# A change to a kernel

A Trainium2 kernel in raw Bass. Each change is traced through the code before it is run; then its result is given, and at the end why.

## The inputs

From the reference program:

~~~python
kernel_name = 'mk_decoder_postln_d1_seqx_r4_331bc4'
~~~

The reference program's inputs, by name, type and shape:

~~~text
x: float32 [16, 112, 1024]
ctx_4096: float32 [16, 375, 1024]
L0_attn_Wqkv: float32 [1024, 768]
L0_attn_bqkv: float32 [768]
L0_attn_Wo: float32 [256, 1024]
L0_attn_bo: float32 [1024]
L0_xattn_Wq: float32 [1024, 1024]
L0_xattn_bq: float32 [1024]
L0_xattn_Wk: float32 [1024, 1024]
L0_xattn_bk: float32 [1024]
L0_ffn_gate_qweight: int32 [128, 2752]
L0_ffn_gate_scales: float32 [8, 2752]
L0_ffn_gate_qzeros: int32 [8, 344]
L0_ffn_gate_g_idx: int32 [1024]
L0_ffn_up_qweight: int32 [128, 2752]
L0_ffn_up_scales: float32 [8, 2752]
L0_ffn_up_qzeros: int32 [8, 344]
L0_ffn_up_g_idx: int32 [1024]
L0_ffn_down_qweight: int32 [344, 1024]
L0_ffn_down_scales: float32 [21, 1024]
L0_ffn_down_qzeros: int32 [21, 128]
L0_ffn_down_g_idx: int32 [2752]
~~~

## The kernel

This version passes the check below. Parts that the changes do not touch are left out, as marked.

~~~python
from contextlib import ExitStack
import numpy as np
import concourse.bass as bass
from concourse import mybir
F32 = mybir.dt.float32
F16 = mybir.dt.float16
BF16 = mybir.dt.bfloat16
I32 = mybir.dt.int32
U32 = mybir.dt.uint32
ALU = mybir.AluOpType
ACT = mybir.ActivationFunctionType
AX = mybir.AxisListType
RMAX = bass.bass_isa.ReduceOp.max
P = 128
EPS = 1e-5
PASSES = ((0, 0), (0, 1), (1, 0))
def decoder_layer(nc, t_in, out):
    x_d, ctx_d = t_in["x"], t_in["ctx_4096"]
    NB, S, D = x_d.shape
    CTX = ctx_d.shape[1]
# ... lines 21 to 24 left out
    KC = D // P
    HC = HD // P
    GB = 4
    NG = NB // GB
    TG = GB * S
    NT = NB * S
    NI = -(-FF // P)
    FP = NI * P
# ... lines 33 to 35 left out
    CP = [min(P, CTX - c * P) for c in range(-(-CTX // P))]
    CC = len(CP)
    XS = 1024.0
# ... lines 39 to 48 left out
    with ExitStack() as ctx:
        def sem(name):
            return ctx.enter_context(nc.semaphore(name))
# ... lines 52 to 55 left out
        def carve(byte, shape, dt):
            size = {F32: 4, I32: 4, U32: 4, F16: 2, BF16: 2}[dt]
            n = int(np.prod(shape)) * size
            assert byte % 4 == 0 and n % 4 == 0 and byte + n <= ARENA, (byte, n)
            v = arena[:, byte // 4:(byte + n) // 4]
            if dt is not F32:
                v = v.bitcast(dt)
            if len(shape) == 2:
                v = v.rearrange("p (a b) -> p a b", b=shape[1])
            elif len(shape) == 3:
                v = v.rearrange("p (a b c) -> p a b c", b=shape[1], c=shape[2])
            elif len(shape) == 4:
                v = v.rearrange("p (a b c d) -> p a b c d", b=shape[1], c=shape[2], d=shape[3])
            return v
        at_x2t = 0
        at_tab = at_x2t + KC * NT * 4
        at_rest = at_tab + 4 * 2 * D + 2 * FP + 2 * 2 * D
# ... lines 73 to 77 left out
        at_ctx = at_m + KC * D * 4
        at_ctxt = at_ctx + 3 * CC * D * 4
        at_pt3 = at_ctxt + KC * CTX * 4
        at_ub = at_pt3 + CC * S * 4
# ... lines 82 to 84 left out
        sel = [carve(at_tab + m * 4 * P, [2, P], BF16) for m in range(2)]
        tabc = [carve(at_tab + 8 * P + s * 8 * P, [2, 2 * P], BF16) for s in range(2)]
        selc = carve(at_tab + 24 * P, [P], BF16)
# ... lines 88 to 99 stand in the diff
        acc_u = carve(at_ctxt, [D], F32)
        part = carve(at_ctxt + 4 * D, [D], F32)
# ... lines 102 to 112 left out
        xs = carve(at_ctx, [GB, D], F32)
        v_sb = carve(at_ctx + GB * D * 4, [GB, HD], F32)
        bo_b = carve(at_ctx + (GB + 1) * D * 4, [D], F32)
        vb_b = carve(at_ctx + (GB + 2) * D * 4, [HD], F32)
        xr = carve(at_ctxt, [2, D], F32)
# ... lines 118 to 126 stand in the diff
        at_tmp = at_ctx + (GB + 2) * D * 4 + HD * 4
        idx_b = carve(at_tmp, [2, D], BF16)
        idx_w = carve(at_tmp + 4 * D, [FF], BF16)
        assert at_tmp + 4 * D + 2 * FF <= at_ctxt
# ... lines 131 to 170 left out
        ident = sb("ident", [P, P], F32)
        ones = sb("ones", [P, 1], F32)
        ident_h = sb("ident_f16", [P, P], F16)
        sp_ = sb("logits", [P, CTX + 1], F32)
        small = sb("small", [P, 192], F32)
        used = [0]
        def col(name, n=1):
            used[0] += n
            return small[:, used[0] - n:used[0]]
        bqk = col("bqk", 2 * HC)
        mx1, nm1, rs1, rc1 = col("mx1", GB), col("nm1", GB), col("rs1", GB), col("rc1", GB)
        st, mv, ve, rstd, mhalf = col("st", 12), col("mv", 2), col("ve"), col("rstd"), col("mhalf")
        bqc, bkc, v2, v2s, c0 = col("bqc", KC), col("bkc", KC), col("v2", KC), col("v2s", KC), col("c0")
        rr, nm3, rs3, rc3 = col("rr", GB), col("nm3"), col("rs3", GB), col("rc3", GB)
        amx, amr, pw, fac = col("amx", 3), col("amr", 3), col("pw", 4), col("fac", 3)
        inv_g, sc_u, inv_d, ghu = col("inv_g"), col("sc_u"), col("inv_d"), col("ghu")
        rowid, nib, four = col("rowid", 1), col("nib", 1), col("masks", KC)
        row8, row21, rq, rsg, rex, rfac = [col(a, n) for a, n in (
            ("row_mod_groups", 1), ("row_mod_down_groups", 1), ("row_int", 3), ("row_sign", 2), ("row_exponent", 2),
# ... lines 190 to 195 stand in the diff
        xmx, xmr, pwx, fx, abv, pwb, fo, ko, kq = [col(a) for a in ("xmx", "xmr", "pwx", "fx", "abv", "pwb", "fo", "ko", "kq")]
# ... lines 197 to 202 stand in the diff
        CT_ACT, CT_DVE = (0, 1, 2, 3, 4, 6), (5, 7)
        NA, ND = len(CT_ACT), len(CT_DVE)
        LOW = 1e-25
# ... lines 206 to 212 left out
        s_xt = sem("xT_in_psum"); s_xh = sem("xT_hi_ready"); s_xl = sem("xT_lo_ready")
# ... lines 214 to 216 left out
        s_xm = sem("x_max_ready"); s_xr1 = sem("x_max_all"); s_xf1 = sem("x_factor_step")
        s_gf = sem("group_factor_step"); s_ko = sem("output_factor")
# ... lines 219 to 226 stand in the diff
        s_ml = sem("m_lo_ready"); s_gl = sem("g_lo_ready"); s_ih = sem("f16_identity"); s_seen2 = sem("wait_seen")
        s_ube = sem("u_rows_copied")
# ... lines 229 to 241 left out
        s_cx = [sem(f"ctx_chunk{c}_in") for c in range(CC)]
        s_ct = sem("ctxT_in_psum"); s_cta = sem("ctxT_even_copied"); s_ctd = sem("ctxT_odd_copied")
        s_g = sem("g_in_psum"); s_ge = sem("g_copied"); s_re = sem("row_term_ready")
# ... lines 245 to 262 left out
        def rows(ap, n):
            return ap[bass.ds(n * S, S), :]
        x_rows = x_d.rearrange("b s d -> (b s) d")
        NLN = 2 * NB
        NGATHER = 3 * NI - 1
        def down_no(i):
            if isinstance(i, int) and i >= NI - 2:
                return NGATHER - NI + i
            return 3 * i + 4
# ... lines 272 to 278 stand in the diff
            for b in range(GB):
                n = g * GB + b
                yield b, n, (lambda k, b=b: has or b + k < GB)
        def wd_parts(i):
            if isinstance(i, int):
                return [wd[:, i, l, :] for l in range(2)]
            return [wd[:, bass.ds(i, 1), l, :].rearrange("p o c -> p (o c)") for l in range(2)]
        T = {}
        @block.vector
        def _(dve):
# ... lines 289 to 316 left out
            def x_max(g):
                for b in range(GB):
                    dve.wait_ge(s_xs[b], 16 * g + 16)
                dve.tensor_reduce(xmx[0:S, :], xs[0:S, :, :].rearrange("p b d -> p (b d)"), AX.X, ALU.max,
                                  apply_absolute_value=True).then_inc(s_xm, 1)
            def x_factor(g):
                k = [0]
                def step(ins):
                    ins.then_inc(s_xf1, 1)
                    k[0] += 1
                    dve.wait_ge(s_xf1, 4 * g + k[0])
# ... lines 328 to 332 left out
            def group_factors(g):
                k = [0]
                def step(ins):
                    ins.then_inc(s_gf, 1)
                    k[0] += 1
                    dve.wait_ge(s_gf, 5 * g + k[0])
# ... lines 339 to 343 left out
            def self_attention(g, more, beside=()):
# ... lines 345 to 358 left out
                dve.reciprocal(rc1[0:S, :], rs1[0:S, :]).then_inc(s_rc, 1)
# ... lines 360 to 394 left out
            def step(ins):
                ins.then_inc(s_t, 1)
                steps[0] += 1
                dve.wait_ge(s_t, steps[0])
            def table_rows():
                dve.wait_ge(s_tin[0], 144)
                for m in range(3):
                    step(dve.tensor_reduce(amx[:, m:m + 1], s_all[:, at_fl[m]:at_fl[m + 1]], AX.X, ALU.max,
                                           apply_absolute_value=True))
# ... lines 404 to 473 left out
            def w_step(ins):
                ins.then_inc(s_wf1, 1)
# ... lines 476 to 483 left out
            def wo_split():
                dve.wait_ge(s_wo, 16)
                dve.tensor_reduce(wmx[:, 2:3], wo.rearrange("p c n -> p (c n)"), AX.X, ALU.max,
                                  apply_absolute_value=True).then_inc(s_wm, 1)
# ... lines 488 to 497 left out
            for h, landed in enumerate((s_w0, s_w1)):
# ... lines 499 to 502 left out
                dve.tensor_reduce(wmx[:, h:h + 1], wqkv[:, h * KC // 2:(h + 1) * KC // 2, :].rearrange("p c f -> p (c f)"),
                                  AX.X, ALU.max, apply_absolute_value=True).then_inc(s_wm, 1)
# ... lines 505 to 532 left out
            def row_term(n, b):
                dve.wait_ge(s_xr3[b % 2], slot_fills(n, b))
                dve.wait_ge(s_yout[b % 2], 16 * NB // 2 + slot_fills(n, b))
                if not known(n, 2):
                    dve.wait_ge(s_x2t, 2 * (n - 1))
                dve.tensor_tensor_reduce(yo[0:S, b % 2, :], xr3[0:S, b % 2, :], u_b[0:S, :], 1.0, 0.0,
                                         ALU.mult, ALU.add, rr[0:S, b:b + 1]).then_inc(s_re, 1)
            def softmax_in(n, b):
                dve.wait_ge(s_re, n + 1)
                dve.tensor_scalar(rr[0:S, b:b + 1], rr[0:S, b:b + 1], c0[0:S, :], D ** -0.5, ALU.add,
# ... lines 543 to 549 stand in the diff
            def context_t(n):
# ... lines 551 to 582 stand in the diff
                for c in range(CC):
                    ins = dve.scalar_tensor_tensor(pt3[0:CP[c], 1, c, :], bk[4][0:CP[c], c * P:c * P + S], XS,
                                                   pt3[0:CP[c], 0, c, :], ALU.mult, ALU.subtract)
                ins.then_inc(s_pl, 1)
            def x2t_lo(n):
                for j in range(2):
                    dve.wait_ge(s_hi, 2 * n + j + 1)
                    dve.scalar_tensor_tensor(x2t[:, 1, 4 * j:4 * j + 4, bass.ds(n * S, S)],
                                             bk[j][:, 0:TG].rearrange("p (a t) -> p a t", a=4), XS,
                                             x2t[:, 0, 4 * j:4 * j + 4, bass.ds(n * S, S)],
                                             ALU.mult, ALU.subtract).then_inc(s_lo, 1)
            def add_attended(n, b):
                y = yo[0:S, b % 2, :]
# ... lines 596 to 602 stand in the diff
                    cols = slice(h * HALF, (h + 1) * HALF)
                    dve.wait_ge(s_at, 2 * n + h + 1)
                    dve.scalar_tensor_tensor(y[:, cols], bk[6 + h][0:S, :], rc3[0:S, b:b + 1],
                                             xr3[0:S, b % 2, cols], ALU.mult, ALU.add).then_inc(s_y3, 1)
            def normalise(n, b):
                y = yo[0:S, b % 2, :]
                norm_stats(y, NB + n, s_y3, 2 * n + 1)
                norm_apply(y, NB + n, s_n)
            def cross_attention(g, more):
                for b, n, has in batches(g, more):
                    softmax_in(n, b)
# ... lines 614 to 624 stand in the diff
                        row_term(n + 1, (b + 1) % GB)
                    if has(2):
                        context_lo(n + 2, (b + 2) % GB, 0)
                        context_lo(n + 2, (b + 2) % GB, 1)
                    if not known(n, 1):
                        x2t_lo(n - 1)
                    if has(2):
                        context_lo(n + 2, (b + 2) % GB, 2)
            k = [0]
            def factor_step(ins):
                ins.then_inc(s_fs, 1)
                k[0] += 1
                dve.wait_ge(s_fs, k[0])
            def largest_of_m(lo, hi, to):
# ... lines 639 to 660 stand in the diff
            dve.tensor_reduce(mag[:, 1:2], v2, AX.X, ALU.max, apply_absolute_value=True).then_inc(s_mm, 1)
            dve.wait_ge(s_mf, 1)
            factor_step(dve.tensor_scalar(magr[:, 0:1], magr[:, 0:1], LOW, None, ALU.max))
            factor_step(dve.scalar_tensor_tensor(magr[:, 1:2], magr[:, 0:1], 1024.0, magr[:, 1:2], ALU.mult, ALU.add))
            factor_step(dve.tensor_scalar(pwg.bitcast(I32), magr.bitcast(I32), 0x7F800000, None, ALU.bitwise_and))
            factor_step(dve.reciprocal(mag, pwg))
            factor_step(dve.tensor_scalar(fm, mag[:, 0:1], 2.0 ** 14, None, ALU.mult))
            FM = k[0]
            factor_step(dve.tensor_scalar(kg, pwg[:, 0:1], mag[:, 1:2], 1 / XS, ALU.mult, ALU.mult))
# ... lines 670 to 677 stand in the diff
                                         ALU.subtract).then_inc(s_ml, 1)
# ... lines 679 to 684 stand in the diff
            row_term(0, 0)
            cross_attention(0, True)
            with dve.Fori(1, NG - 1) as g:
                cross_attention(g, True)
            cross_attention(NG - 1, False)
            normalise(NB - 1, (NB - 1) % 2)
            def dequant(q, kind, s, e):
                w = wbuf[kind]
                if kind < 2:
# ... lines 694 to 697 left out
                    dve.tensor_tensor(w.bitcast(U32).rearrange("p (j n) -> p j n", j=8),
                                      qw[s][kind].unsqueeze(1).to_broadcast([P, 8, P]),
                                      four.bitcast(U32).unsqueeze(2).to_broadcast([P, 8, P]),
                                      ALU.bitwise_and).then_inc(s_dq, 1)
                else:
                    dve.wait_ge(s_qd, 16 * (e + 1))
                    dve.tensor_scalar(w.bitcast(U32), w.bitcast(U32), nib.bitcast(U32), 15,
                                      ALU.logical_shift_right, ALU.bitwise_and).then_inc(s_dq, 1)
# ... lines 706 to 767 left out
        def _(pool):
            pool.memset(ident[:], 1.0).then_inc(s_cc, 1)
            pool.memset(mhalf, -0.5).then_inc(s_const, 1)
            pool.iota(rowid.bitcast(I32), pattern=[[0, 1]], base=0, channel_multiplier=1).then_inc(s_const, 1)
# ... lines 772 to 776 left out
            pool.tensor_copy(ident_h[:], ident[:]).then_inc(s_ih, 1)
# ... lines 778 to 780 left out
            def x_largest(g):
                pool.wait_ge(s_xm, g + 1)
                pool.sem_inc(s_seen2, 1)
                pool.partition_all_reduce(xmr, xmx, P, RMAX).then_inc(s_xr1, 1)
# ... lines 785 to 798 left out
            pool.partition_all_reduce(wmr[:, 0:2], wmx[:, 0:2], P, RMAX).then_inc(s_wr, 1)
            pool.wait_ge(s_wm, 3)
            pool.partition_all_reduce(wmr[:, 2:3], wmx[:, 2:3], P, RMAX).then_inc(s_wr, 1)
# ... lines 802 to 806 left out
            pool.partition_all_reduce(amr, amx, P, RMAX).then_inc(s_amx, 1)
# ... lines 808 to 818 left out
            def m_chunk(e, i):
                m = 2 * e + i
                pool.wait_ge(s_wq[i], 16 * (e + 1))
                pool.tensor_tensor(part.rearrange("p (c x) -> p c x", c=KC), wq[i],
                                   bkc.unsqueeze(2).to_broadcast([P, KC, P]), ALU.mult).then_inc(s_uc, 1)
                for k, w in enumerate((D // 2, D // 4, D // 8)):
                    pool.wait_ge(s_uc, 4 * m + k + 1)
                    to = part[:, 0:w] if w > P else acc_u[:, bass.ds(m * P, P)]
                    pool.tensor_tensor(to, part[:, 0:w], part[:, w:2 * w], ALU.add).then_inc(s_uc, 1)
                pool.wait_ge(s_uc, 4 * m + 4)
                pool.tensor_tensor(part, wk[:, bass.ds(m, 1), :].rearrange("p o d -> p (o d)"),
                                   bqc[:, bass.ds(m, 1)].to_broadcast([P, D]), ALU.mult).then_inc(s_pu, 1)
# ... lines 831 to 837 left out
            def g_lo(k, y, q):
                t = slice(q * 2 * S, (q + 1) * 2 * S)
                pool.wait_ge(s_ge, k + 1)
                pool.tensor_tensor(gtp[:, 1, y, t], g_f, gtp[:, 0, y, t], ALU.subtract).then_inc(s_gl, 1)
            def cross_attention(g, more):
                for b, n, has in batches(g, more):
                    if not known(n, 1):
                        inverse_std(NB + n - 1, S)
# ... lines 846 to 853 stand in the diff
                g_lo(y, y, 0)
            cross_attention(0, True)
            with pool.Fori(1, NG - 1) as g:
                cross_attention(g, True)
            cross_attention(NG - 1, False)
            inverse_std(2 * NB - 1, S)
# ... lines 860 to 880 left out
        def _(act):
            act.sem_inc(s_me, 2)
            def x_hi(g, places):
                for k in places:
                    act.wait_ge(s_xt, KC * g + k + 1)
                    act.activation(xtp[:, 0, KC - 1 - k, :], bk[xt_bank[k % 4]][:, 0:TG], ACT.Identity, scale=fx).then_inc(s_xh, 1)
            def self_attention(g, more):
# ... lines 888 to 892 left out
                if known(g, 1):
                    act.wait_ge(s_wf1, T["fwo"])
                    for c in range(HC):
                        act.activation(wop[:, c, 0, :], wo[:, c, :], ACT.Identity, scale=fww[:, 1:2]).then_inc(s_woh, 1)
# ... lines 897 to 903 left out
                for c in range(HC):
                    act.wait_ge(s_o, HC * g + c + 1)
                    act.activation(otp[:, 0, c, :], bk[3 - c][:, 0:TG], ACT.Identity, scale=fo).then_inc(s_oh, 1)
# ... lines 907 to 911 left out
            for k in range(KC):
# ... lines 913 to 915 left out
                act.activation(wqp[:, c, 0, :], wqkv[:, c, :], ACT.Identity, scale=fww[:, 0:1]).then_inc(s_wph, 1)
# ... lines 917 to 922 left out
            def m_chunk(e, i, more):
                act.wait_ge(s_m, 2 * e + i + 1)
                if more:
                    act.wait_ge(s_uc, 4 * (2 * e + i) + 1)
                    act.dma_start(wq[i], wq_v[:, :, bass.ds((2 * e + 2 + i) * P, P)]).then_inc(s_wq[i], 16)
                act.activation(m32[:, bass.ds(2 * e + i, 1), :].rearrange("p a b -> p (a b)"),
                               psum[:, i * 1024:(i + 1) * 1024], ACT.Identity).then_inc(s_me, 1)
            def x1t_hi(m, b, bank):
                for j in range(2):
                    act.wait_ge(s_x1t, 2 * m + j + 1)
                    act.activation(xtp[:, 0, 4 * j:4 * j + 4, b * S:(b + 1) * S],
                                   bk[bank + j][:, 0:TG].rearrange("p (a t) -> p a t", a=4),
                                   ACT.Identity, scale=XS).then_inc(s_x1h, 1)
            def g_out(k, y, q):
                act.wait_ge(s_g, k + 1)
                act.activation(gtp[:, 0, y, q * 2 * S:(q + 1) * 2 * S], bk[2 + y % 2][:, 0:2 * S], ACT.Identity,
                               scale=kg, bias=v2s[:, y:y + 1])
                if not known(k, 1):
                    act.wait_ge(s_gl, k)
                act.activation(g_f, bk[2 + y % 2][:, 0:2 * S], ACT.Identity, scale=kg,
                               bias=v2s[:, y:y + 1]).then_inc(s_ge, 1)
            def context_t(n, chunks):
                for c in chunks:
                    act.wait_ge(s_ct, KC * n + c + 1)
# ... lines 947 to 957 stand in the diff
                    act.activation(x2t[:, 0, 4 * j:4 * j + 4, bass.ds(n * S, S)],
                                   bk[j][:, 0:TG].rearrange("p (a t) -> p a t", a=4),
                                   ACT.Identity, scale=XS).then_inc(s_hi, 1)
            def probs_hi(n):
                act.wait_ge(s_pt3, n + 1)
                for c in range(CC):
                    ins = act.activation(pt3[0:CP[c], 0, c, :], bk[4][0:CP[c], c * P:c * P + S], ACT.Identity, scale=XS)
                ins.then_inc(s_ph, 1)
# ... lines 966 to 997 left out
            for i in range(2):
                act.wait_ge(s_yout[i], 16 * (NB // 2 + 1))
# ... lines 1000 to 1013 left out
            for c in reversed(range(KC)):
                if c < KC - 2:
                    act.wait_ge(s_ml, KC - 2 - c)
                act.activation(mp[:, c, 0, :], m32[:, c, :], ACT.Identity, scale=fm).then_inc(s_mh, 1)
# ... lines 1018 to 1038 left out
            def hidden(i, t):
# ... lines 1040 to 1043 left out
                act.activation(g_act[0:n, :], bk[t % 2][0:n, 0:TG], ACT.Silu, scale=inv_g[0:n, :]).then_inc(s_si, 1)
# ... lines 1045 to 1071 left out
        def _(pe):
            def transposed_rows(g, places):
                for k in places:
# ... lines 1075 to 1082 left out
                    mm.then_inc(s_xt, 1)
# ... lines 1084 to 1155 left out
            def x1_transposed(m, b, bank):
                pe.wait_ge(s_xs3[b % 2], 8 * (m - b % 2) + 16)
                for j in range(2):
                    for a in range(4):
                        mm = pe.transpose(bk[bank + j][:, a * S:(a + 1) * S],
                                          xs3[0:S, b % 2, (4 * j + a) * P:(4 * j + a + 1) * P], ident[0:S, 0:S])
                    mm.then_inc(s_x1t, 1)
            def m_chunk(e, i):
                pe.wait_ge(s_wq[i], 16 * (e + 1))
                pe.wait_ge(s_me, 2 * e + i + 1)
                for h in range(2):
# ... lines 1167 to 1179 stand in the diff
            pe.wait_ge(s_pv, 5)
            pe.wait_ge(s_pu, 2 * KC)
            for y in range(KC):
                pe.matmul(bk[6][:, y:y + 1], acc_v[:, y * P:(y + 1) * P], ones[:], start=True, stop=True)
            pe.matmul(bk[6][0:S, KC:KC + 1], pc[:, 0:1].to_broadcast([P, S]), ones[:], start=True, stop=True).then_inc(s_v2, 1)
            pe.wait_ge(s_uc, 4 * KC)
            for h in range(2):
                mm = pe.matmul(psum[0:S, 2048 + h * HALF:2048 + (h + 1) * HALF], ones[:].to_broadcast([P, S]),
# ... lines 1188 to 1193 left out
            def context_t(n, b, chunks=range(KC)):
                if chunks[0] == 0:
                    pe.wait_ge(s_cl, CC * (n + 1))
                for c in chunks:
                    if c == 2 and known(n, 1):
                        pe.wait_ge(s_v2e, 1)
                    elif c == 2 and not known(n, 2):
                        pe.wait_ge(s_y3, 2 * (n - 1))
                    if c == 0 and not known(n, 2):
                        pe.wait_ge(s_lo, 2 * (n - 1) - 1)
                    if c in (4, 5, 6, 7):
# ... lines 1205 to 1227 left out
            def attended(n, b):
                pe.wait_ge(s_pl, n + 1)
                for h in range(2):
                    product(bk[6 + h][0:S, :], [(pt3[0:CP[r], w, r, :], cxp[b % 2][0:CP[r], a, r, h * HALF:(h + 1) * HALF])
                                                for r in range(CC) for w, a in PASSES]).then_inc(s_at, 1)
            def x2_transposed(n, b):
                pe.wait_ge(s_n, NB + n + 1)
# ... lines 1235 to 1239 left out
            def cross_attention(g, more):
                for b, n, has in batches(g, more):
                    if known(n, 1):
                        context_t_out(0)
                    else:
                        pe.wait_ge(s_x1l, 2 * (n + GB) if more else 2 * NB)
                    logits(n, b)
                    if has(2):
                        pe.wait_ge(s_ge, KC + 4 * n - 1)
                        g_chunk(4 * (b % 2), 1 - b // 2)
                    if has(1):
                        context_t(n + 1, (b + 1) % GB, range(KC // 2))
                    if has(2):
                        pe.wait_ge(s_ge, KC + 4 * n)
                        g_chunk(4 * (b % 2) + 1, 1 - b // 2)
                    if has(1):
                        context_t(n + 1, (b + 1) % GB, range(KC // 2, KC))
                    probs_t(n)
                    if has(2):
                        pe.wait_ge(s_ge, KC + 4 * n + 1)
                        g_chunk(4 * (b % 2) + 2, 1 - b // 2)
# ... lines 1261 to 1266 stand in the diff
                        pe.wait_ge(s_ge, KC + 4 * n + 2)
                        g_chunk(4 * (b % 2) + 3, 1 - b // 2)
                    if not known(n, 1):
                        if not known(n, 2):
# ... lines 1271 to 1275 left out
            for c in reversed(range(KC)):
                pe.wait_ge(s_ml, KC - c)
                for y in range(2):
                    for w, a in PASSES:
                        mm = pe.matmul(bk[2 + y][:, 0:2 * S], mp[:, c, w, y * P:(y + 1) * P], xtp[:, a, c, 0:2 * S],
                                       start=(c == KC - 1 and (w, a) == PASSES[0]),
# ... lines 1282 to 1287 stand in the diff
            pe.wait_ge(s_ube, 1)
            cross_attention(0, True)
            with pe.Fori(1, NG - 1) as g:
                cross_attention(g, True)
            cross_attention(NG - 1, False)
            def free_banks(q):
                if not isinstance(q, int) or q > 0:
                    pe.wait_ge(s_wf, q)
            def gather_strips(q, pieces):
                free_banks(q)
                for j in range(8):
# ... lines 1299 to 1301 left out
                    for m, table, lo, hi in pieces:
                        to, of = out, table[rows_, m, :]
                        if hi - lo < P:
                            to = out.rearrange("p (h c) -> p h c", h=2)[:, :, lo:hi]
                            of = of.rearrange("p (h c) -> p h c", h=2)[:, :, 0:hi - lo]
# ... lines 1307 to 1343 left out
            pe.wait_ge(s_y3, 2 * NB)
# ... lines 1345 to 1347 left out
            pe.wait_ge(s_lo, 2 * (NB - 1) + 1)
            x2_transposed(NB - 1, 1)
            gather_gu(1, 1, 0, 0)
            pe.wait_ge(s_lo, 2 * NB + 1)
# ... lines 1352 to 1376 left out
        def _(sp):
# ... lines 1378 to 1407 left out
            def load_group(g):
                sp.wait_ge(s_xt, KC * g)
# ... lines 1410 to 1424 left out
            for m in range(2):
                sp.dma_start(idx_d[m * D:(m + 1) * D].rearrange("(p c) -> p c", p=P),
                             x_bf[0][:, m * KC:(m + 1) * KC]).then_inc(s_ixo, 16)
            sp.dma_start(idx_d[2 * D:].rearrange("(p c) -> p c", p=64), x_bf[1][0:64, 0:NX[1]]).then_inc(s_ixo, 16)
            self_attention(NG - 2, False, True)
            sp.wait_ge(s_ixo, 48)
# ... lines 1431 to 1442 left out
            for m in range(2):
                sp.dma_start(tabr_d[m, 3 * GU:, :].rearrange("g n -> (g n)").rearrange("(p c) -> p c", p=64),
# ... lines 1445 to 1463 stand in the diff
            def load_rows(m, b):
# ... lines 1465 to 1470 stand in the diff
                    sp.dma_start(cx[:, c, :], ctx_rows[bass.ds(base, P), :]).then_inc(s_cx[c], 16)
                    return
                even = CP[c] // 16 * 16
                sp.dma_start(cx[0:even, c, :], ctx_rows[bass.ds(base, even), :]).then_inc(s_cx[c], 16)
# ... lines 1475 to 1484 stand in the diff
            sp.dma_start(tab_d[0:3 * GD, :], dtab_d[0:3 * GD, :]).then_inc(s_tin[2], 16)
# ... lines 1486 to 1493 stand in the diff
                load_rows(m, m % 2)
            next_ctx(2)
            def cross_attention(g, loop):
                for b in range(GB):
                    n = g * GB + b
                    if loop or n + 2 < NB:
# ... lines 1500 to 1506 left out
                    if known(n, NB) and n == NB - 1:
                        sp.wait_ge(s_l, NB)
                        load_chunk(0, 0, P)
                        load_chunk(1, 1, P)
                    sp.wait_ge(s_n, NB + n + 1)
                    sp.dma_start(rows(x2_d, n), yo[0:S, b % 2, :]).then_inc(s_yout[b % 2], 16)
            def load_chunk(i, s, w):
                for m, name in enumerate(("gate", "up")):
                    to = qw[s][m][:, 0:w] if w == P else qw[s][0][:, m * w:(m + 1) * w]
                    sp.dma_start(to, t_in[f"L0_ffn_{name}_qweight"][:, bass.ds(i * P, w)].bitcast(
                        U32)).then_inc(s_qw[s], 16)
                for r in range(4):
                    for lo, hi in ((0, 3 * GU), (3 * GU, 4 * GU)):
                        at = 0 if lo == 0 else P
                        sp.dma_start(tabc[s][32 * r + lo:32 * r + hi, :, at:at + w],
                                     tabr_d[:, lo:hi, bass.ds(i * P, w)].rearrange("m g c -> g m c")).then_inc(s_tc[s], 16)
# ... lines 1523 to 1526 left out
            def load_down(i, w):
                rows8 = t_in["L0_ffn_down_qweight"][bass.ds(i * (P // 8), w // 8), :]
                sp.dma_start(wbuf[2].bitcast(I32)[0:w, :], rows8.unsqueeze(1).to_broadcast([w // 8, 8, D])).then_inc(s_qd, 16)
                sp.dma_start(selc, seld_d[bass.ds(i, 1)].rearrange("o q c -> q (o c)")).then_inc(s_sc, 16)
# ... lines 1531 to 1557 left out
            sp.wait_ge(s_yout[(NB - 1) % 2], 16 * (NB + 1))
            sp.wait_ge(s_lo, 2 * NB + 1)
# ... lines 1560 to 1573 left out
            def load_tile(tile, s):
                sp.dma_start(ht[s].rearrange("p i l c -> p (i l c)"),
                             h_d[bass.ds(tile, 1)].rearrange("o p i l c -> p (o i l c)")).then_inc(s_ht[s], 16)
            def load_x2(tile, s):
                sp.dma_start(xf[s], x2_d[bass.ds(tile * P, P), :]).then_inc(s_xf[s], 16)
# ... lines 1579 to 1582 left out
            def down_tile(tile, s, more):
# ... lines 1584 to 1589 left out
                sp.dma_start(out_rows[bass.ds(tile * P, P), :], yf[s]).then_inc(s_fin[s], 16)
# ... lines 1591 to 1600 left out
def kernel(**inputs):
# ... lines 1602 to 1607 left out
    for name in _INS:
        a = _np.ascontiguousarray(inputs[name])
        arrays[f"in_{name}"] = a
        t_in[name] = nc.dram_tensor(f"in_{name}", a.shape, _mybir.dt.from_np(a.dtype), kind="ExternalInput").ap()
# ... lines 1612 to 1615 left out
~~~

## The check

Each version is built for the chip and then run in the instruction-level simulator with its race detector on. The run must end, and the outputs must be finite and agree with the reference within bounds. A version can fail by a data race, a semaphore race, a deadlock, NaN or inf, wrong values, a read of memory that it has not written, or a refusal by the build. The simulator fills memory that was never written with NaN and refuses most reads of bytes that still belong to an earlier tile.

## Change 1, to the kernel above

~~~diff
--- before.py
+++ after.py
@@ -88,12 +88,7 @@
         tab_d = carve(at_tab + 28 * P, [D], BF16)
         xr3 = carve(at_tab + 28 * P + 2 * D, [2, D], F32)
         g_f = carve(at_tab + 28 * P + 10 * D, [2 * S], F32)
-        at_cf = at_tab + 28 * P + 10 * D + 8 * S
-        cmall = carve(at_cf, [NB, 2], F32)
-        cm16, cr16 = carve(at_cf + 8 * NB, [NB], F32), carve(at_cf + 12 * NB, [NB], F32)
-        facs = carve(at_cf + 16 * NB, [NB, 3], F32)
-        cur = carve(at_cf + 28 * NB, [GB, 3], F32)
-        assert at_cf + 28 * NB + 12 * GB <= at_rest
+        assert at_tab + 28 * P + 10 * D + 8 * S <= at_rest
         yo = carve(at_yo, [2, D], F32)
         xtp = carve(at_xt, [2, KC, TG], F16)
         gtp = carve(at_gt, [2, KC, TG], F16)
@@ -118,9 +113,6 @@
         xs3 = carve(at_xs, [2, D], F32)
         cx = carve(at_ctx, [CC, D], F32)
         cxp = [carve(at_ctx + (1 + i) * CC * D * 4, [2, CC, D], F16) for i in range(2)]
-        stage = [carve(at_ctx + i * CC * D * 4, [CC, D], F32) for i in range(3)]
-        STAGED = list(range(1, NB)) + [0]
-        assert (NB - 1) % 3 == 0
         cxt = carve(at_ctxt, [2, KC, CTX], F16)
         pt3 = carve(at_pt3, [2, CC, S], F16)
         u_b = carve(at_ub, [D], F32)
@@ -190,6 +182,8 @@
             ("row_factor", 2))]
         mgp, mag, magr, pwg = col("mgp", 3), col("mag", 2), col("magr", 2), col("pwg", 2)
         fm, kg, ig = col("fm"), col("kg"), col("ig")
+        cmx, cm1, pwc = col("cmx", CC + 1), col("cm1"), col("pwc")
+        fc, il, ia = col("fc", GB), col("il", GB), col("ia", GB)
         pc = col("pc", KC)
         wmx, wmr, pww, fww = col("wmx", 3), col("wmr", 3), col("pww", 2), col("fww", 2)
         kw, kwo, k4 = col("kw"), col("kwo"), col("k4")
@@ -197,6 +191,7 @@
         assert used[0] <= 192, used[0]
         psum = ctx.enter_context(nc.psum_tensor("psum", [P, 8 * 512], F32))
         bk = [psum[:, i * 512:(i + 1) * 512] for i in range(8)]
+        rows_of_max = (bk[7][:, 0:P], bk[2][:, 2 * P:3 * P])
         bkh = [b.bitcast(F16).rearrange("p (l c) -> p l c", l=2) for b in bk]
         xt_bank = (0, 1, 6, 7)
         ct_bank = (0, 1, 6, 7)
@@ -219,8 +214,7 @@
         s_x1t = sem("x1T_in_psum"); s_x1h = sem("x1T_hi_ready"); s_x1l = sem("x1T_lo_ready")
         s_xs3 = [sem(f"x1_rows_in{i}") for i in range(2)]; s_xr3 = [sem(f"x1_residual_in{i}") for i in range(2)]
         s_ch = sem("ctx_hi_ready"); s_cl = sem("ctx_lo_ready"); s_cm = sem("ctx_max_ready")
-        s_cr = sem("ctx_max_all"); s_cf = sem("ctx_factor_step"); s_pk = sem("ctx_factor_picked")
-        s_sg = [sem(f"ctx_staged{i}") for i in range(3)]; s_sm = sem("ctx_max_step"); s_ixo = sem("safe_indices_out")
+        s_cr = sem("ctx_max_rows_in_psum"); s_cs = sem("ctx_max_step"); s_cf = sem("ctx_factor_step"); s_ixo = sem("safe_indices_out")
         s_sc = sem("down_selection_in"); s_selo = sem("down_selection_out")
         s_ub = sem("u_rows_in_psum"); s_pv = sem("bqbk_parts"); s_pu = sem("bqWk_parts"); s_uc = sem("Wqbk_parts")
         s_mm = sem("m_max_step"); s_mf = sem("m_max_all"); s_fs = sem("m_factor_step"); s_mh = sem("m_hi_ready")
@@ -272,7 +266,7 @@
         def is_last(i):
             return isinstance(i, int) and i == NI - 1
         def chunk_in(n, c):
-            return (32 if c == CC - 1 else 16) * n
+            return (32 if c == CC - 1 else 16) * (n + 1)
         def known(n, limit):
             return isinstance(n, int) and n < limit
         def batches(g, has):
@@ -543,7 +537,7 @@
                                   ALU.mult).then_inc(s_rb, 1)
                 dve.wait_ge(s_l, n + 1)
                 dve.wait_ge(s_rb, n + 1)
-                dve.tensor_scalar(sp_[0:S, 0:CTX], bk[5][0:S, 0:CTX], cur[0:S, b, 2:3], rr[0:S, b:b + 1],
+                dve.tensor_scalar(sp_[0:S, 0:CTX], bk[5][0:S, 0:CTX], il[0:S, b:b + 1], rr[0:S, b:b + 1],
                                   ALU.mult, ALU.add).then_inc(s_le, 1)
                 dve.wait_ge(s_le, n + 1)
                 dve.tensor_reduce(nm3[0:S, :], sp_[0:S, 0:CTX], AX.X, ALU.max, negate=True).then_inc(s_lm, 1)
@@ -551,32 +545,31 @@
                 for c in CT_DVE:
                     dve.wait_ge(s_ct, KC * n + c + 1)
                     dve.tensor_copy(cxt[:, :, c, :], bkh[ct_bank[c % 4]][:, :, 0:CTX]).then_inc(s_ctd, 1)
-            def context_max(k):
-                n, of = STAGED[k], stage[k % 3]
-                dve.wait_ge(s_sg[k % 3], 64 * (k // 3 + 1))
-                dve.tensor_reduce(cmall[:, n, 0:1], of[:, 0:CC - 1, :].rearrange("p c d -> p (c d)"), AX.X, ALU.max,
-                                  apply_absolute_value=True)
-                dve.tensor_reduce(cmall[0:CP[-1], n, 1:2], of[0:CP[-1], CC - 1, :], AX.X, ALU.max,
-                                  apply_absolute_value=True).then_inc(s_sm, 1)
-            c_steps = [0]
-            def c_step(ins):
-                ins.then_inc(s_cf, 1)
-                c_steps[0] += 1
-                dve.wait_ge(s_cf, c_steps[0])
-            def context_factors():
-                dve.wait_ge(s_cr, 1)
-                c_step(dve.tensor_scalar(cr16, cr16, LOW, None, ALU.max))
-                c_step(dve.tensor_scalar(cr16.bitcast(I32), cr16.bitcast(I32), 0x7F800000, None, ALU.bitwise_and))
-                c_step(dve.tensor_scalar(facs[:, :, 1], cr16, 2.0 ** -14 / XS, None, ALU.mult))
-                c_step(dve.reciprocal(cm16, cr16))
-                c_step(dve.tensor_scalar(facs[:, :, 0], cm16, 2.0 ** 14, None, ALU.mult))
-                dve.tensor_copy(cur[:, 0:2, 0:2], facs[:, 0:2, 0:2]).then_inc(s_pk, 2)
-            def pick_factors(n, b):
-                one = facs[:, n, :] if isinstance(n, int) else facs[:, bass.ds(n, 1), :].rearrange("p a b -> p (a b)")
-                dve.tensor_copy(cur[:, b, :], one).then_inc(s_pk, 1)
+            def context_max(n, c):
+                dve.wait_ge(s_cx[c], chunk_in(n, c))
+                ins = dve.tensor_reduce(cmx[0:CP[c], c:c + 1], cx[0:CP[c], c, :], AX.X, ALU.max,
+                                        apply_absolute_value=True)
+                if c == CC - 1:
+                    ins.then_inc(s_cs, 1)
+                    dve.wait_ge(s_cs, n + 1)
+                    dve.tensor_reduce(cm1, cmx, AX.X, ALU.max).then_inc(s_cm, 1)
+            def context_factor(n, b, undo=True):
+                k = [0]
+                def step(ins):
+                    ins.then_inc(s_cf, 1)
+                    k[0] += 1
+                    dve.wait_ge(s_cf, 4 * n + k[0])
+                dve.wait_ge(s_cr, n + 1)
+                step(dve.tensor_reduce(pwc, rows_of_max[0 if known(n, 1) else 1], AX.X, ALU.max))
+                step(dve.tensor_scalar(pwc.bitcast(I32), pwc.bitcast(I32), 0x7F800000, None, ALU.bitwise_and))
+                if undo:
+                    dve.tensor_scalar(il[:, b:b + 1], pwc, ig, None, ALU.mult)
+                dve.tensor_scalar(ia[:, b:b + 1], pwc, 2.0 ** -14 / XS, None, ALU.mult)
+                step(dve.reciprocal(fc[:, b:b + 1], pwc))
+                step(dve.tensor_scalar(fc[:, b:b + 1], fc[:, b:b + 1], 2.0 ** 14, None, ALU.mult))
             def context_lo(n, b, c):
                 dve.wait_ge(s_ch, CC * n + c + 1)
-                dve.scalar_tensor_tensor(cxp[b % 2][0:CP[c], 1, c, :], cx[0:CP[c], c, :], cur[0:CP[c], b, 0:1],
+                dve.scalar_tensor_tensor(cxp[b % 2][0:CP[c], 1, c, :], cx[0:CP[c], c, :], fc[0:CP[c], b:b + 1],
                                          cxp[b % 2][0:CP[c], 0, c, :], ALU.mult, ALU.subtract).then_inc(s_cl, 1)
             def probs_lo(n):
                 dve.wait_ge(s_ph, n + 1)
@@ -596,7 +589,7 @@
                 dve.wait_ge(s_ex3, n + 1)
                 dve.reciprocal(rc3[0:S, b:b + 1], rs3[0:S, b:b + 1]).then_inc(s_rc3, 1)
                 dve.wait_ge(s_rc3, 2 * n + 1)
-                dve.tensor_scalar(rc3[0:S, b:b + 1], rc3[0:S, b:b + 1], cur[0:S, b, 1:2], None,
+                dve.tensor_scalar(rc3[0:S, b:b + 1], rc3[0:S, b:b + 1], ia[0:S, b:b + 1], None,
                                   ALU.mult).then_inc(s_rc3, 1)
                 dve.wait_ge(s_rc3, 2 * n + 2)
                 for h in range(2):
@@ -614,11 +607,17 @@
                     if not known(n, 1):
                         normalise(n - 1, (b + 1) % 2)
                     if has(2):
-                        pick_factors(n + 2, (b + 2) % GB)
+                        context_max(n + 2, 0)
                     if has(1):
                         context_t(n + 1)
+                    if has(2):
+                        context_max(n + 2, 1)
                     probs_lo(n)
+                    if has(2):
+                        context_max(n + 2, 2)
                     add_attended(n, b)
+                    if has(2):
+                        context_factor(n + 2, (b + 2) % GB)
                     if more:
                         x1t_lo(n + GB, b, 4)
                     if has(1):
@@ -639,22 +638,21 @@
                 dve.wait_ge(s_me, 2 + hi)
                 factor_step(dve.tensor_reduce(mgp[:, to:to + 1], m32[:, lo:hi, :].rearrange("p a b -> p (a b)"), AX.X,
                                               ALU.max, apply_absolute_value=True))
-            c_step(dve.memset(cmall.rearrange("p n k -> p (n k)"), 0.0))
-            for k_ in range(12):
-                context_max(k_)
+            factor_step(dve.memset(cmx, 0.0))
+            factor_step(dve.memset(cmx[:, CC:], LOW))
+            for c in range(CC):
+                context_max(0, c)
+            context_factor(0, 0, False)
             x1t_lo(0, 0, 4)
             x1t_lo(1, 1, 6)
             largest_of_m(0, 5, 0)
-            for k_ in range(12, NB):
-                context_max(k_)
-            dve.wait_ge(s_sm, NB)
-            dve.tensor_reduce(cm16, cmall, AX.X, ALU.max).then_inc(s_cm, 1)
             x1t_lo(2, 2, 4)
             x1t_lo(3, 3, 6)
-            largest_of_m(5, 7, 1)
-            context_factors()
             for c in range(CC):
                 context_lo(0, 0, c)
+            for c in range(CC):
+                context_max(1, c)
+            largest_of_m(5, 7, 1)
             largest_of_m(7, 8, 2)
             dve.tensor_reduce(mag[:, 0:1], mgp, AX.X, ALU.max).then_inc(s_mm, 1)
             dve.wait_ge(s_v2e, 1)
@@ -670,8 +668,7 @@
             factor_step(dve.tensor_scalar(v2s, v2, mag[:, 1:2], 2.0 ** 14, ALU.mult, ALU.mult))
             factor_step(dve.tensor_scalar(ig, pwg[:, 1:2], 2.0 ** -28 * D ** -0.5, None, ALU.mult))
             T["fm"], T["g"] = FM, k[0]
-            c_step(dve.tensor_scalar(facs[:, :, 2], facs[:, :, 1], ig, XS * 2.0 ** 14, ALU.mult, ALU.mult))
-            c_step(dve.tensor_copy(cur[:, 0:2, 2:3], facs[:, 0:2, 2:3]))
+            dve.tensor_scalar(il[:, 0:1], ia[:, 0:1], ig, XS * 2.0 ** 14, ALU.mult, ALU.mult)
             for c in reversed(range(KC)):
                 dve.wait_ge(s_mh, KC - c)
                 dve.scalar_tensor_tensor(mp[:, c, 1, :], m32[:, c, :], fm, mp[:, c, 0, :], ALU.mult,
@@ -679,6 +676,7 @@
             context_t(0)
             dve.wait_ge(s_ub, 1)
             dve.tensor_copy(u_b[0:S, :], psum[0:S, 2048:3072]).then_inc(s_ube, 1)
+            context_factor(1, 1)
             for c in range(CC):
                 context_lo(1, 1, c)
             dve.wait_ge(s_ube, 1)
@@ -846,8 +844,6 @@
                     if has(2):
                         for k in range(4):
                             g_lo(KC + 4 * n + k, 4 * (b % 2) + k, 1 - b // 2)
-            pool.wait_ge(s_cm, 1)
-            pool.partition_all_reduce(cr16, cm16, P, RMAX).then_inc(s_cr, 1)
             pool.wait_ge(s_mm, 2)
             pool.partition_all_reduce(magr, mag, P, RMAX).then_inc(s_mf, 1)
             for y in range(KC):
@@ -947,11 +943,9 @@
                     act.activation(cxt[:, :, c, :], bkh[ct_bank[c % 4]][:, :, 0:CTX], ACT.Identity).then_inc(s_cta, 1)
             def context_hi(n, b, c):
                 if c == 0:
-                    act.wait_ge(s_pk, n + 1)
-                if not known(n, 1):
-                    act.wait_ge(s_cx[c], chunk_in(n, c))
+                    act.wait_ge(s_cf, 4 * n + 4)
                 act.activation(cxp[b % 2][0:CP[c], 0, c, :], cx[0:CP[c], c, :], ACT.Identity,
-                               scale=cur[0:CP[c], b, 0:1]).then_inc(s_ch, 1)
+                               scale=fc[0:CP[c], b:b + 1]).then_inc(s_ch, 1)
             def x2t_hi(n):
                 for j in range(2):
                     act.wait_ge(s_x2t, 2 * n + j + 1)
@@ -1167,13 +1161,20 @@
                     mm = product(bk[2 * i + h], [(wq[i][:, c, :], wk[:, c, h * HALF:(h + 1) * HALF])
                                                  for c in range(KC)])
                 mm.then_inc(s_m, 1)
+            def largest_of_context(n):
+                pe.wait_ge(s_cm, n + 1)
+                pe.matmul(rows_of_max[0 if known(n, 1) else 1], cm1[:, 0:1].to_broadcast([P, P]), ident[:],
+                          start=True, stop=True).then_inc(s_cr, 1)
             with pe.Fori(0, KC // 2 - 1) as e:
                 for i in range(2):
                     m_chunk(e, i)
+            largest_of_context(0)
             for i in range(2):
                 if i:
                     pe.wait_ge(s_x1l, 4)
                 x1_transposed(2 * i, 2 * i, 4)
+                if i == 0:
+                    pe.wait_ge(s_cf, 1)
                 x1_transposed(2 * i + 1, 2 * i + 1, 6)
                 m_chunk(KC // 2 - 1, i)
             pe.wait_ge(s_x1l, 2 * GB)
@@ -1261,6 +1262,8 @@
                     if has(1):
                         context_t_out(n + 1)
                     attended(n, b)
+                    if has(2):
+                        largest_of_context(n + 2)
                     if more:
                         x1_transposed(n + GB, b, 4)
                     if has(2):
@@ -1282,6 +1285,7 @@
                                        stop=(c == 0 and (w, a) == PASSES[-1]))
                     if c == 0:
                         mm.then_inc(s_g, 1)
+            largest_of_context(1)
             for y in range(2, KC):
                 pe.wait_ge(s_ge, y - 1)
                 g_chunk(y, 0)
@@ -1445,19 +1449,6 @@
                              z_bf[0][64 * m:64 * m + 64, :]).then_inc(s_tabo, 16)
             sp.dma_start(dtab_d[3 * GD:, :].rearrange("g n -> (g n)").rearrange("(p c) -> p c", p=P),
                          z_bf[1]).then_inc(s_tabo, 16)
-            ctx_rows = ctx_d.rearrange("b s d -> (b s) d")
-            def stage_ctx(k):
-                n, to = STAGED[k], stage[k % 3]
-                if k >= 3:
-                    sp.wait_ge(s_sm, k - 2)
-                base, even = n * CTX, CP[-1] // 16 * 16
-                for at in range(0, CTX - CP[-1], P):
-                    sp.dma_start(to[:, at // P, :], ctx_rows[base + at:base + at + P, :]).then_inc(s_sg[k % 3], 16)
-                at = CTX - CP[-1]
-                for lo, hi in ((0, even), (even, CP[-1])):
-                    sp.dma_start(to[lo:hi, CC - 1, :], ctx_rows[base + at + lo:base + at + hi, :]).then_inc(s_sg[k % 3], 16)
-            sp.wait_ge(s_xt, KC * NG)
-            stage_ctx(0)
             self_attention(NG - 1, False, False)
             for i in range(2):
                 sp.wait_ge(s_yout[i], 16 * (NB // 2 + 1))
@@ -1465,6 +1456,7 @@
                 sp.dma_start(xs3[0:S, b % 2, :], rows(x1_d, m)).then_inc(s_xs3[b % 2], 16)
             def load_residual(n, b):
                 sp.dma_start(xr3[0:S, b % 2, :], rows(x1_d, n)).then_inc(s_xr3[b % 2], 16)
+            ctx_rows = ctx_d.rearrange("b s d -> (b s) d")
             def load_ctx(n, c):
                 base = n * CTX + c * P
                 if c < CC - 1:
@@ -1475,10 +1467,12 @@
                 sp.dma_start(cx[even:CP[c], c, :], ctx_rows[bass.ds(base + even, CP[c] - even), :]).then_inc(s_cx[c], 16)
             def next_ctx(n):
                 for c in range(CC):
-                    sp.wait_ge(s_cl, CC * (n - 1) + c + 1)
+                    if not (isinstance(n, int) and n == 0):
+                        sp.wait_ge(s_cl, CC * (n - 1) + c + 1)
                     load_ctx(n, c)
             for m in range(2):
                 load_rows(m, m)
+            next_ctx(0)
             sp.wait_ge(s_t, T["sel"])
             sp.dma_start(seld_d.rearrange("i q c -> q i c"), sel_w.rearrange("p (i c) -> p i c", c=P)).then_inc(s_selo, 16)
             sp.wait_ge(s_tabo, 16 * 12)
@@ -1486,8 +1480,6 @@
             sp.dma_start(tab_d[64:64 + GD, :], dtab_d[3 * GD:, :]).then_inc(s_tin[2], 16)
             for n in range(2):
                 load_residual(n, n)
-            for k in range(1, NB):
-                stage_ctx(k)
             next_ctx(1)
             for m in range(4, 6):
                 sp.wait_ge(s_x1t, 2 * m - 2)
~~~

### Trace

1. Hunks in order.
- The `cmall`/`cm16`/`cr16`/`facs`/`cur` carves and the `stage` buffers go.
- `small` gains `cmx`, `cm1`, `pwc`, `fc`, `il`, `ia`.
- `rows_of_max` names bank 7 columns 0:128 and bank 2 columns 256:384.
- Semaphores `s_pk`, `s_sg`, `s_sm` go. `s_cs` arrives, and `s_cr`, `s_cf` change meaning.
- `chunk_in` becomes (n+1) fills.
- The logit scale reads `il`. DVE gets `context_max(n, c)` and `context_factor`. `context_lo` reads `fc`, and `add_attended` reads `ia`.
- The DVE loop and prologue are reordered.
- Pool loses its context all-reduce.
- ACT `context_hi` waits `s_cf`.
- PE gets `largest_of_context` at three places and one `s_cf` wait.
- SP drops staging and gains `next_ctx(0)`.

2. Is there room in `small`? D//8 = P gives KC = 8. The old wait of 64 for CC+1 DMAs gives CC = 3. New columns are 4+1+1+12 = 18. `bk[3 - c]` suggests HC of at most 4, so `bqk` is at most 8. The running total is 8, 24, 41, 74, 87, 100, 104, 114, 125, 134, 137, then 155 with the new names, 163, 173, 176, 185. The assertion at 192 holds.

3. Who writes `cmx` and `cm1`? Two `factor_step` memsets give zeros and then LOW in column 3, each waited. `context_max(0, 0..2)` writes columns 0 to 2, the last on `CP[2]` partitions, where the zeros cover the rest. `s_cs` >= n+1 is waited before `tensor_reduce(cm1, cmx)`, and earlier DVE writes precede it in the FIFO. All 128 partitions of `cm1` are finite and at least LOW.

4. Are `cmx` and `cm1` rewritten too early? For n=0, 1, 2, each `context_max(n+1, ...)` follows `context_factor(n)`, which waited `s_cr` >= n+1. PE has then read `cm1`, and its matmul waited `s_cm`, so the reduce is finished. No hazard.

5. Does the PE product give the maximum? The stationary operand `cm1` broadcast to [128,128] and the moving `ident` give out[m, j] = cm1[j]. The row maximum is the global maximum on every partition. fp32 operands into PSUM are legal, and 128 columns fit one bank.

6. Are the factors right? `fc` = 2^14/pow2 and `ia` = pow2·2^-14/XS, as before. For n=0, `il` = ia·ig·XS·2^14 = pow2·ig. For later n, `il` = pwc·ig. This agrees with the removed `facs[:, :, 2]`. `ig` is stepped before `context_factor(1, 1)`. The untracked writes of `il` and `ia` are followed by waited steps before they are read. Slot (b+2)%4 was last used two batches before. The numbers match.

7. Counts of `s_cf`: four steps per n, so 1..4, 5..8, and for n = NB-1 it ends at 4·NB. ACT waits 4n+4. One engine increments. PE's wait for 1 means the bank 7 reduce has completed, before `x1_transposed(1, 1, 6)` overwrites bank 7.

8. `s_cx`: n=0 gives 16, 16, 32 and n=1 gives 32, 32, 64, matching `load_ctx`. Reloading chunk c waits `s_cl`, after `context_lo` read it. That waited `s_ch` for ACT's read, and the maximum came earlier on DVE. ACT no longer waits `s_cx`, but `s_cf` follows DVE's wait on all chunks.

9. What did `cx` cover before the load? It overlaps `xs`. SP issues `next_ctx(0)` after both `s_yout` waits for the x1 rows. `cxp[0]` covers `v_sb` and `bo_b`, used up by the same rows. `idx_b` starts past 6·D·4 bytes, inside `cxp[1]` only, which ACT writes after `s_cf` 8. That follows `next_ctx(1)`, issued after the `s_tabo` and `T["sel"]` waits.

10. Can the prologue deadlock? PE finishes chunks 0 to 5, then waits `s_cm` 1, fed by SP and DVE alone. DVE then takes `s_cr` 1, `x1t_lo(0)` and `x1t_lo(1)`, which release PE's `s_x1l` 4. `context_lo(0)` gives `s_cl` 1..3, SP loads n=1, and DVE raises `s_cm` to 2. DVE passes the `s_ml` loop before `context_factor(1, 1)`, so PE reaches `largest_of_context(1)`. The place of `context_hi(1)` on ACT is left out. No cycle is printed.

11. Can the loop deadlock? At n, DVE does maxima n+2 from data loaded by the previous iteration's `next_ctx`. For n=0 that is `next_ctx(2)`, which needs `s_cl` up to 6. PE does `attended(n)` after `s_pl`, then `s_cm` n+3, then `s_cr`. DVE finishes `add_attended` and waits `s_cr` n+3. At the last has(2) batch, n = NB-3, the numbers are NB on both. DVE's order of `context_lo` 0, 1, `x2t_lo`, 2 puts the ACT counterparts late, but those ACT lines are left out. Nothing shown closes a cycle.

12. Does bank 2 collide? After the `mp` loop PE issues `largest_of_context(1)` into bank 2 columns 256:384. ACT's `g_out(0)` may be reading `bk[2][:, 0:2 * S]` after `s_g` 1, with no order between them. Later DVE reads columns 256:384 while `g_chunk(2)` may write columns 0:2S. The Trainium skill's PSUM page says that two engines on one bank and quadrant collide on the chip even at disjoint columns. In bytes they are disjoint, since 2S is at most 256. Whether the check flags this depends on whether it compares banks or bytes, and no printed line settles that.

13. Does `g_chunk` spoil the stored maxima? By the same PSUM page, `first_mm` clears bits and not data, and unwritten bytes stay readable. `largest_of_context` starts only between finished groups in bank 2, so no partial sum loses its bits. The next overwrite of columns 256:384, for n+3, waits `s_cm` n+4, which DVE raises after reading n+2. The bytes are ordered.

14. Weighing. Values, counts and byte-level orders close. The riskiest new access is the shared use of bank 2 in step 12. Its bytes are kept apart by columns and ordered by `s_cr` and `s_cm`, but its bank is not. The unseen ACT order is a second risk. The forecast is a pass, with a bank conflict as the main alternative.

Verdict before the run: it passes the check (chance of passing: 60 in 100).

### Result

The version failed with a data race.

~~~text
PsumBankConflict: PSUM bank conflict (core 0): Activation READ(psum) and the earlier PE WRITE(psum) both use PSUM bank 2, partitions 0-31, and nothing orders them: the earlier instruction is PE instruction #1437 and engine Activation is only synchronized with PE instructions through #1433.
Prior Instruction I-5461 :  PE Matmult wait:S[ctx_max_ready]>=2 out=[dt.float32@psum_set+1280:[[4096, 128], [1, 128]]] in=[dt.float32@ident_set:[[128, 128], [1, 128]], dt.float32@small_set+137:[[192, 128], [0, 128]]] start_tensor_calc=True stop_tensor_calc=True tile_size=(128, 128) tile_position=(0, 0)  update:S[ctx_max_rows_in_psum]++1
Current Instruction I-3233 : ACT Activation wait:S[g_in_psum]>=1 out=[dt.float16@arena_set+52992:[[103936, 128], [1, 224]]] in=[dt.float32@psum_set+1024:[[4096, 128], [1, 224]], dt.float32@small_set+61:[[192, 128], [1, 1]], dt.float32@small_set+131:[[192, 128], [1, 1]], 0] func=ActivationFunctionType.Identity 
~~~

## Trying a fix

Step 12 found it: I-5461 is `largest_of_context(1)` at `psum_set+1280`, I-3233 is `g_out(0)` reading from `+1024` after `g_in_psum` 1. The later bank 2 maxima share the fault. Bank 7, once `s_ctd` or `s_y3` shows it read, cures all.

~~~diff
--- before.py
+++ after.py
@@ -192,5 +192,5 @@
         psum = ctx.enter_context(nc.psum_tensor("psum", [P, 8 * 512], F32))
         bk = [psum[:, i * 512:(i + 1) * 512] for i in range(8)]
-        rows_of_max = (bk[7][:, 0:P], bk[2][:, 2 * P:3 * P])
+        rows_of_max = bk[7][:, 0:P]
         bkh = [b.bitcast(F16).rearrange("p (l c) -> p l c", l=2) for b in bk]
         xt_bank = (0, 1, 6, 7)
@@ -561,5 +561,5 @@
                     dve.wait_ge(s_cf, 4 * n + k[0])
                 dve.wait_ge(s_cr, n + 1)
-                step(dve.tensor_reduce(pwc, rows_of_max[0 if known(n, 1) else 1], AX.X, ALU.max))
+                step(dve.tensor_reduce(pwc, rows_of_max, AX.X, ALU.max))
                 step(dve.tensor_scalar(pwc.bitcast(I32), pwc.bitcast(I32), 0x7F800000, None, ALU.bitwise_and))
                 if undo:
@@ -1164,5 +1164,5 @@
             def largest_of_context(n):
                 pe.wait_ge(s_cm, n + 1)
-                pe.matmul(rows_of_max[0 if known(n, 1) else 1], cm1[:, 0:1].to_broadcast([P, P]), ident[:],
+                pe.matmul(rows_of_max, cm1[:, 0:1].to_broadcast([P, P]), ident[:],
                           start=True, stop=True).then_inc(s_cr, 1)
             with pe.Fori(0, KC // 2 - 1) as e:
@@ -1264,4 +1264,5 @@
                     attended(n, b)
                     if has(2):
+                        pe.wait_ge(s_y3, 2 * (n + 1))
                         largest_of_context(n + 2)
                     if more:
@@ -1286,4 +1287,5 @@
                     if c == 0:
                         mm.then_inc(s_g, 1)
+            pe.wait_ge(s_ctd, ND)
             largest_of_context(1)
             for y in range(2, KC):
~~~

`s_ctd` 2 follows the copy of chunk 7, and `s_y3` 2(n+1) follows DVE's last read of `attended(n)`. The next printed writer of bank 7 is `context_t`, whose `s_cl` wait follows `context_factor`. DVE reaches both new counts before it waits for `s_cr`, so they close no cycle. The place of `context_t(0)` on PE and ACT's loop order are left out, and the first stop may have hidden a fault there. Chance of passing: 82 in 100.

The patched version passed the check.

The run confirms that the patched lines close the reported conflict and show no other; it was not run on a chip. The patch cures the fault. It gives up an overlap: `pe.wait_ge(s_y3, 2 * (n + 1))` holds the product and PE's later work until DVE finishes `add_attended(n)`. "The later bank 2 maxima share the fault" goes beyond the message, which shows one pair. No run tested either new wait alone.

## Why change 1 failed

The deciding rule is in the Trainium skill's PSUM page: two engines on one bank and quadrant collide even at disjoint columns. Before the change the maxima went through Pool's `partition_all_reduce(cr16, cm16, P, RMAX)` and never entered PSUM, so bank 2 held only g there. By that page a chip is exposed too, with `PSUM_COLLISION` and wrong reads where the accesses overlap in time; not run.

The trace in hindsight. Step 12 cited the skill's rule, then left the verdict to "whether it compares banks or bytes". The check fails a version for a data race, and the skill's rule counts by bank and quadrant, so an access with no order in one bank should have decided the forecast. Step 14 then ranked an established unordered access below a pass.

Step 12 also named DVE's read of the maxima against later `g_chunk` writes in bank 2. For n = 1 no printed wait separates the read from `g_chunk(2, 0)`, so that second conflict is likely real, not run. The patched version closes it by keeping every maximum in bank 7. Step 12 did not name the loop's own form of the reported pair: `largest_of_context(n + 2)` follows the third `g_chunk` with no printed `s_ge` wait for ACT's copy. Whether left-out lines already ordered them is not shown; the patched version no longer puts the two in one bank.

Step 2's totals are an upper bound: `cm1` at +137 and `kg` at +131 imply four fewer columns than its sum, so `bqk` has 4. The 192 limit still holds.

To carry over. When a change adds a read or a write in a PSUM bank that another engine also reads or writes, check order by bank and quadrant. Disjoint columns do not close the question.
